# A change to a kernel

A Trainium2 kernel in Tile. Each change is traced through the code before it is run; then its result is given, and at the end why.

## The inputs

From the reference program:

~~~python
kernel_name = 'mk_decoder_preln_d2_seqx_r4_3b2358'
~~~

The reference program's inputs, by name, type and shape:

~~~text
x: float32 [16, 112, 512]
ctx_2048: float32 [16, 375, 512]
mask_BxSx4224_bf0: bool [16, 112, 1056]
L0_attn_weight_qkv: float32 [768, 512]
L0_attn_weight_proj: float32 [512, 512]
L0_xattn_ln_w: float32 [512]
L0_xattn_ln_b: float32 [512]
L0_xattn_wq: float32 [2048, 512]
L0_xattn_wq_scale: float32 []
L0_xattn_q_in_scale: float32 [512]
L0_xattn_wqx: float32 [2048, 512]
L0_xattn_wqx_scale: float32 []
L0_xattn_qx_in_scale: float32 [512]
L0_xattn_wk: float32 [1024, 512]
L0_xattn_wk_scale: float32 []
L0_xattn_k_in_scale: float32 [512]
L0_xattn_wv: float32 [1024, 512]
L0_xattn_wv_scale: float32 []
L0_xattn_v_in_scale: float32 [512]
L0_xattn_w_kv_x: float32 [2048, 512]
L0_xattn_qln_w: float32 [128]
L0_xattn_qln_b: float32 [128]
L0_xattn_kln_w: float32 [128]
L0_xattn_kln_b: float32 [128]
L0_xattn_qxln_w: float32 [128]
L0_xattn_qxln_b: float32 [128]
L0_xattn_kxln_w: float32 [128]
L0_xattn_kxln_b: float32 [128]
L0_xattn_wproj: float32 [512, 4096]
L0_xattn_proj_w_scale: float32 []
L0_xattn_proj_in_scale: float32 []
L0_xattn_proj_smooth: float32 [4096]
L0_ffn_gate_w: float32 [512, 8]
L0_ffn_w1: float32 [8, 512, 448]
L0_ffn_w2: float32 [8, 448, 512]
L0_ffn_w3: float32 [8, 512, 448]
L0_ffn_sw1: float32 [512, 448]
L0_ffn_sw2: float32 [448, 512]
L0_ffn_sw3: float32 [512, 448]
L0_ffn_expert_bias: float32 [8]
L1_attn_Wq: float32 [512, 512]
L1_attn_bq: float32 [512]
L1_attn_Wk: float32 [512, 512]
L1_attn_bk: float32 [512]
L1_attn_Wv: float32 [512, 512]
L1_attn_bv: float32 [512]
L1_attn_Wo: float32 [512, 512]
L1_attn_bo: float32 [512]
L1_xattn_wq: float32 [512, 512]
L1_xattn_wk: float32 [512, 512]
L1_xattn_wv: float32 [512, 512]
L1_xattn_wo: float32 [512, 512]
L1_ffn_W_up: float32 [2048, 512]
L1_ffn_W_gate: float32 [2048, 512]
L1_ffn_W_down: float32 [512, 2048]
~~~

## The kernel

This version passes the check below. Parts that the changes do not touch are left out, as marked.

~~~python
import math
from contextlib import ExitStack
import concourse.bass as bass
import concourse.tile as tile
from concourse import mybir
from concourse._compat import with_exitstack
from concourse.masks import make_identity
F32 = mybir.dt.float32
BF16 = mybir.dt.bfloat16
U16 = mybir.dt.uint16
AF = mybir.ActivationFunctionType
ALU = mybir.AluOpType
AX = mybir.AxisListType
PSUM = bass.MemoryType.PSUM
DRAM = bass.MemoryType.DRAM
P = 128
B, S, D = 16, 112, 512
SC = 375
CC = 125
NCH = 3
KC = D // P
GB = 4
NB = B // GB
NT = GB * S
E, HID = 8, 448
HC = 112
FQ = 4
SLOTS, SLOT = 4, 6144
NEG = -1.0e30
EPS = 1e-5
ROUND = 1.5 * 2.0**23
FP8_MAX = 448.0
V_LNW, V_LNB, V_INS, V_QLN, V_KLN, V_QXLN, V_KXLN, V_SMOOTH, V_BQ, V_BK, V_END = (
    0, 4, 8, 24, 26, 28, 30, 32, 64, 68, 72,
)
S_WQ, S_WK, S_WV, S_WQX, S_PIN, S_PW, S_END = 0, 1, 2, 3, 4, 5, 6
def bc(ap, shape):
    return ap.to_broadcast(shape)
class Ctx:
    pass
def chunks(slot, at, c, n, rows=P):
    return slot[:rows, at : at + c * n].rearrange("p (c n) -> p c n", c=c)
def row_stats(k, rows, t):
    nc, n = k.nc, len(rows)
    st = k.small.tile([t, n, 6], F32, tag="bn_st", name="bn_st")
    mv = k.small.tile([t, n, 2], F32, tag="bn_mv", name="bn_mv")
    rs = k.small.tile([t, n], F32, tag="bn_rs", name="bn_rs")
    for i, r in enumerate(rows):
        nc.vector.bn_stats(st[:, i, :], r)
        nc.vector.bn_aggr(mv[:, i, :], st[:, i, :])
    nc.scalar.activation(rs, mv[:, :, 1], AF.Sqrt, bias=k.eps[:t])
    nc.vector.reciprocal(rs, rs)
    return mv, rs
def normalize(k, dst, src, mv, rs, i):
    k.nc.vector.tensor_scalar(
        dst, src, mv[:, i, 0:1], rs[:, i : i + 1], ALU.subtract, ALU.mult
    )
def transposed(k, src, t):
    ps = k.psum.tile([P, KC, t], F32, tag="tr", name="ps_xt", bufs=2)
    for c in range(KC):
        k.nc.tensor.transpose(ps[:, c, :], src[:, c * P : (c + 1) * P], k.ident[:t, :t])
    return ps
def block_xt(k, wk, rows, t):
    nc = k.nc
    xt = wk.tile([P, KC, len(rows) * t], F32, tag="xt", name="xt", bufs=2)
    mv, rs = row_stats(k, rows, t)
    for i, r in enumerate(rows):
        xn = wk.tile([t, D], F32, tag="xn", name="xn", bufs=2)
        normalize(k, xn, r, mv, rs, i)
        nc.scalar.copy(xt[:, :, i * t : (i + 1) * t], transposed(k, xn, t))
    return xt
def softmax_rows(k, wk, ps, t, n, kk, scale, mask):
    nc = k.nc
    sc = wk.tile([t, n, kk], F32, tag="sm_s", name="sm_s", bufs=3)
    mx = k.small.tile([t, n], F32, tag="sm_m", name="sm_m")
    sm = k.small.tile([t, n], F32, tag="sm_d", name="sm_d")
# ... lines 77 to 80 left out
        src, scale = sc, 1.0
    else:
        src = ps
    nc.vector.tensor_reduce(mx, src, AX.X, ALU.max)
    nc.vector.tensor_tensor(sc, src, bc(mx.unsqueeze(2), [t, n, kk]), ALU.subtract)
    nc.scalar.activation(sc, sc, AF.Exp, scale=scale)
# ... lines 87 to 90 left out
def narrow_heads(k, wk, xt, t, ng, qw, q_evac, kw, k_evac, v_of, scale, mask):
    nc, n = k.nc, ng * t
    at = wk.tile([P, KC, GB * t], F32, tag="at", name="at", bufs=2)
    for g in range(KC):
        qp = k.psum.tile([P, 512], F32, tag="mm", name="ps_q", bufs=3)
# ... lines 96 to 99 left out
        qt = wk.tile([P, GB * t], F32, tag="qt", name="qt", bufs=2)
        q_evac(qt[:, :n], qp[:, :n], g)
        kp = k.psum.tile([P, 512], F32, tag="mm", name="ps_k", bufs=3)
# ... lines 103 to 113 left out
        for i in range(ng):
            tok = slice(i * t, (i + 1) * t)
            ps = k.psum.tile([t, 4, t], F32, tag="sc", name="ps_s", bufs=2)
            nc.tensor.matmul(ps, qt[:, tok], kd[:, :, tok], start=True, stop=True)
            pr = softmax_rows(k, wk, ps, t, 4, t, scale, mask)
            pt = k.psum.tile([t, 4, t], F32, tag="tr", name="ps_pt", bufs=2)
            for j in range(4):
                nc.tensor.transpose(pt[:, j, :], pr[:, j, :], k.ident[:t, :t])
            ptt = wk.tile([t, 4, t], F32, tag="ptt", name="ptt", bufs=2)
            nc.scalar.copy(ptt, pt)
            av = k.psum.tile([P, t], F32, tag="acc", name="ps_av", bufs=1)
# ... lines 125 to 131 left out
def out_rows(k, at, w, i, t, nk=KC):
    po = k.psum.tile([t, D], F32, tag="mm", name="ps_o", bufs=3)
    for c in range(nk):
        k.nc.tensor.matmul(
            po, at[:, c, i * t : (i + 1) * t], w[:, c, :], start=c == 0, stop=c == nk - 1
        )
    return po
def diagonals(k, pool, n):
    k.diag, k.n_diag = [], 0
    for i in range(2):
        kd = pool.tile([P, 4, n], F32, tag=f"kd{i}", name=f"kd{i}")
        k.nc.gpsimd.memset(kd, 0.0)
        k.diag.append(kd)
def stage_attn0(k):
    nc, slot = k.nc, k.slots["attn0", 0]
# ... lines 147 to 150 left out
    with k.tc.tile_pool(name="s1", bufs=1) as wk:
        mask = wk.tile([P, P], F32, tag="mask", name="mask")
# ... lines 153 to 162 left out
        diagonals(k, wk, GB * P)
        def keep(dst, src, *_):
            nc.scalar.copy(dst, src)
        def keep_k(dst, src, g, j):
            (nc.vector.tensor_copy if j % 2 else nc.scalar.copy)(dst, src)
        total = B * S // P
        rows = [k.x_rows[:, i, :] for i in range(total)]
        for i, row in enumerate(rows):
            nc.scalar.dma_start(out=row, in_=k.a["x_sb"][i * P : (i + 1) * P, :])
        for t0 in range(0, total, GB):
            ng = min(GB, total - t0)
            xt = block_xt(k, wk, rows[t0 : t0 + ng], P)
            vn = wk.tile([P, GB, P], F32, tag="vn", name="vn", bufs=2)
            for i in range(ng):
                pv = k.psum.tile([P, P], F32, tag="mm", name="ps_v", bufs=3)
# ... lines 178 to 198 left out
def load_residual(k):
    rows = k.x_dram.rearrange("(s b) d -> b s d", b=B)
    for b in range(B):
        k.nc.sync.dma_start(out=k.x[:, b, :], in_=rows[b])
def to_fp8(k, y, m, t):
    nc = k.nc
    nc.vector.tensor_scalar(y, y, FP8_MAX, -FP8_MAX, ALU.min, ALU.max)
    nc.vector.tensor_scalar(m.bitcast(U16), y.bitcast(U16), 0x7F80, None, ALU.bitwise_and)
    nc.vector.tensor_scalar(m, m, 2.0**-6, 1.5 * 2.0**20, ALU.max, ALU.mult)
    nc.vector.tensor_tensor(t, y, m, ALU.add)
    nc.vector.tensor_tensor(t, t, m, ALU.subtract)
def head_norm(k, wk, x, t, n):
    nc = k.nc
    mean = k.small.tile([t, n], F32, tag=f"hn_m{n}", name="hn_m")
    var = k.small.tile([t, n], F32, tag=f"hn_v{n}", name="hn_v")
    sq = wk.tile([t, n, P], F32, tag="sq", name="sq", bufs=1)
# ... lines 215 to 221 left out
    nc.gpsimd.tensor_tensor(x, x, bc(var.unsqueeze(2), [t, n, P]), ALU.mult)
def scaled_shift(k, dst, src, at):
    k.nc.scalar.activation(
        dst, src, AF.Identity, bias=k.vec[:, at + 1 : at + 2], scale=k.vec[:, at : at + 1]
    )
def project_heads(k, wk, av, acc, wp, h0, first, last):
    nc = k.nc
    y = wk.tile([P, 4, S], BF16, tag="cat_y", name="cat_y", bufs=2)
    m = wk.tile([P, 4, S], BF16, tag="cat_m", name="cat_m", bufs=2)
    t = wk.tile([P, 4, S], F32, tag="cat_t", name="cat_t", bufs=2)
    nc.vector.tensor_tensor(
        y, av, bc(k.r_smooth[:, h0 : h0 + 4].unsqueeze(2), [P, 4, S]), ALU.mult
    )
    to_fp8(k, y, m, t)
    for h in range(4):
        nc.tensor.matmul(
            acc, t[:, h, :], wp[:, h, :], start=first and h == 0, stop=last and h == 3
        )
def add_scaled(k, b, acc):
    k.nc.vector.scalar_tensor_tensor(
        k.x[:, b, :], acc, k.c_proj[:S], k.x[:, b, :], ALU.mult, ALU.add
    )
def stage_fp8_self(k):
    nc = k.nc
    slots = [k.slots["self", q] for q in range(4)]
    with k.tc.tile_pool(name="s2a", bufs=1) as wk:
        for b in range(B):
            z = k.x[:, b, :]
            for i in range(2):
                mv, rs = row_stats(k, [z], S)
                xn = wk.tile([S, D], F32, tag=f"xn{i}", name=f"xn{i}", bufs=2)
# ... lines 253 to 255 left out
            ln = wk.tile([P, KC, S], F32, tag="ln", name="ln", bufs=2)
# ... lines 257 to 260 left out
            y = wk.tile(sh, BF16, tag="xq_y", name="xq_y")
            m = wk.tile(sh, BF16, tag="xq_m", name="xq_m")
            xq = wk.tile(sh, F32, tag="xq", name="xq", bufs=2)
# ... lines 264 to 268 left out
            acc = k.psum.tile([S, D], F32, tag="acc", name="ps_acc", bufs=1)
            for q in range(4):
# ... lines 271 to 274 left out
                qk = wk.tile([S, 6, P], F32, tag="qk", name="qk", bufs=2)
                v = wk.tile([S, 2, P], F32, tag="v", name="v", bufs=2)
                pq = k.psum.tile([S, 512], F32, tag="mm", name="ps_q", bufs=3)
# ... lines 278 to 283 left out
                pkv = k.psum.tile([S, 4, P], F32, tag="mm", name="ps_kv", bufs=3)
# ... lines 285 to 297 left out
                qt = wk.tile([P, 4, S], F32, tag="qt", name="qt", bufs=2)
                kt = wk.tile([P, 2, S], F32, tag="kt", name="kt", bufs=2)
                for dst, h0, n, at in ((qt, 0, 4, V_QLN), (kt, 4, 2, V_KLN)):
                    ps = k.psum.tile([P, n, S], F32, tag="tr", name="ps_t", bufs=2)
# ... lines 302 to 304 left out
                ps = k.psum.tile([S, 4, S], F32, tag="sc", name="ps_s", bufs=2)
# ... lines 306 to 310 left out
                pt = k.psum.tile([S, 4, S], F32, tag="tr", name="ps_pt", bufs=2)
                for h in range(4):
                    nc.tensor.transpose(pt[:, h, :], pr[:, h, :], k.ident[:S, :S])
                ptt = wk.tile([S, 4, S], F32, tag="ptt", name="ptt", bufs=2)
                nc.scalar.copy(ptt, pt)
                av = k.psum.tile([P, 4, S], F32, tag="mm", name="ps_av", bufs=3)
# ... lines 317 to 325 left out
def exp_rows(k, dst, src, scale, sums):
    nc, t = k.nc, dst.shape[0]
    mx = k.small.tile([t, 1], F32, tag="ex_m", name="ex_m", bufs=4)
    nc.vector.tensor_reduce(mx, src, AX.X, ALU.max)
    nc.vector.tensor_scalar(mx, mx, -scale, None, ALU.mult)
    nc.scalar.activation(dst, src, AF.Exp, bias=mx, scale=scale, accum_out=sums)
def stage_fp8_cross(k):
    nc = k.nc
    slots = [k.slots["cross", q] for q in range(4)]
    scale = 1.0 / math.sqrt(P)
    with k.tc.tile_pool(name="s2b", bufs=1) as wk:
        for b in range(B):
            xq = wk.tile([P, KC, S], F32, tag="xq", name="xq", bufs=2)
            nc.sync.dma_start(out=xq, in_=k.xqx_dram[b])
            ct = wk.tile([P, KC, SC], F32, tag="ct", name="ct", bufs=2)
            nc.sync.dma_start(out=ct, in_=k.a["ctx_t"][b])
            acc = k.psum.tile([S, D], F32, tag="acc", name="ps_acc", bufs=1)
            for q in range(4):
# ... lines 344 to 346 left out
                qn = wk.tile([S, 4, P], F32, tag="qn", name="qn", bufs=2)
                kn = wk.tile([CC, 2 * NCH, P], F32, tag="kn", name="kn", bufs=2)
                vn = wk.tile([CC, NCH, 2, P], F32, tag="vn", name="vn", bufs=2)
                pq = k.psum.tile([S, 512], F32, tag="mm", name="ps_q", bufs=3)
# ... lines 351 to 356 left out
                for ch in range(NCH):
                    pkv = k.psum.tile([CC, 4, P], F32, tag="mm", name="ps_kv", bufs=3)
# ... lines 359 to 367 left out
                qt = wk.tile([P, 4, S], F32, tag="qt", name="qt", bufs=2)
                ps = k.psum.tile([P, 4, S], F32, tag="tr", name="ps_t", bufs=2)
# ... lines 370 to 372 left out
                kt = wk.tile([P, 2, SC], F32, tag="kt", name="kt", bufs=2)
                for g in range(2):
                    ps = k.psum.tile([P, NCH, CC], F32, tag="tr", name="ps_t", bufs=2)
# ... lines 376 to 380 left out
                sums = k.small.tile([S, 4], F32, tag="cx_s", name="cx_s")
                heads = []
                for h in range(4):
                    ps = k.psum.tile([S, SC], F32, tag="sc", name="ps_s", bufs=2)
                    nc.tensor.matmul(ps, qt[:, h, :], kt[:, h // 2, :], start=True, stop=True)
                    pr = wk.tile([S, SC], F32, tag="pr", name="pr", bufs=6)
                    exp_rows(k, pr, ps, scale, sums[:, h : h + 1])
                    heads.append(pr)
                nc.vector.reciprocal(sums, sums)
                for h in range(4):
                    nc.vector.tensor_scalar(
                        heads[h], heads[h], sums[:, h : h + 1], None, ALU.mult
                    )
                ptt = wk.tile([CC, NCH, 4, S], F32, tag="ptt", name="ptt", bufs=1)
                for ch in range(NCH):
                    pt = k.psum.tile([CC, 4, S], F32, tag="tr", name="ps_pt", bufs=2)
                    for h in range(4):
                        nc.tensor.transpose(
                            pt[:, h, :], heads[h][:, ch * CC : (ch + 1) * CC], k.ident[:S, :S]
                        )
                    nc.scalar.copy(ptt[:, ch], pt)
                av = k.psum.tile([P, 4, S], F32, tag="mm", name="ps_av", bufs=3)
                for g in range(2):
                    for ch in range(NCH):
# ... lines 405 to 408 left out
                        )
                project_heads(k, wk, av, acc, wp, 16 + 4 * q, q == 0, q == 3)
                if b == B - 1:
                    load_next(k)
            add_scaled(k, b, acc)
def gates(k, wk, xts, gt):
    nc = k.nc
    gw = wk.tile([P, KC, E], F32, tag="gw", name="gw")
    nc.sync.dma_start(out=gw, in_=k.a["L0_ffn_gate_w"].rearrange("(c p) e -> p c e", p=P))
    bias = wk.tile([S, E], F32, tag="gbias", name="gbias")
    nc.sync.dma_start(out=bias, in_=k.a["gate_bias"].partition_broadcast(S))
    sh = [S, B, E]
    new = lambda n: wk.tile(sh, F32, tag=n, name=n)
    one = lambda n: wk.tile([S, B], F32, tag=n, name=n)
    io, s, bs, eq, c, sel = (new(f"g_{n}") for n in ("io", "s", "bs", "eq", "c", "sel"))
    m, d = one("g_m"), one("g_d")
    nc.gpsimd.iota(
        io, pattern=[[0, B], [1, E]], base=0, channel_multiplier=0,
        allow_small_or_imprecise_dtypes=True,
    )
    ps = k.psum.tile(sh, F32, tag="acc", name="ps_g", bufs=1)
    for b in range(B):
        for c4 in range(KC):
            nc.tensor.matmul(
                ps[:, b, :], xts[:, c4, b * S : (b + 1) * S], gw[:, c4, :],
                start=c4 == 0, stop=c4 == KC - 1,
            )
    wide = lambda v: bc(v.unsqueeze(2), sh)
    nc.vector.tensor_reduce(m, ps, AX.X, ALU.max)
    nc.vector.tensor_tensor(s, ps, wide(m), ALU.subtract)
    nc.scalar.activation(s, s, AF.Exp)
    nc.vector.tensor_reduce(d, s, AX.X, ALU.add)
    nc.vector.reciprocal(d, d)
    nc.vector.tensor_tensor(s, s, wide(d), ALU.mult)
    nc.vector.tensor_tensor(bs, s, bc(bias.unsqueeze(1), sh), ALU.add)
    for i in range(2):
        nc.vector.tensor_reduce(m, bs, AX.X, ALU.max)
        nc.vector.tensor_tensor(eq, bs, wide(m), ALU.is_equal)
        nc.vector.scalar_tensor_tensor(c, eq, -64.0, io, ALU.mult, ALU.add)
        nc.vector.tensor_reduce(d, c, AX.X, ALU.min)
        nc.vector.tensor_tensor(eq, c, wide(d), ALU.is_equal)
        if i == 0:
            nc.vector.tensor_copy(sel, eq)
            nc.vector.scalar_tensor_tensor(bs, eq, NEG, bs, ALU.mult, ALU.add)
        else:
            nc.vector.tensor_tensor(sel, sel, eq, ALU.add)
    nc.vector.tensor_tensor(s, s, sel, ALU.mult)
    for g in range(NB):
        pt = k.psum.tile([E, NT], F32, tag="tr", name="ps_gt", bufs=2)
        for i in range(GB):
            nc.tensor.transpose(
                pt[:, i * S : (i + 1) * S], s[:, g * GB + i, :], k.ident[:S, :S]
            )
        nc.vector.tensor_copy(gt[:, g * NT : (g + 1) * NT], pt)
def stage_moe(k):
    nc = k.nc
    with k.tc.tile_pool(name="s3", bufs=1) as wk:
        xt = wk.tile([P, KC, B * S], F32, tag="xts", name="xts")
        for g in range(NB):
            rows = [k.x[:, g * GB + i, :] for i in range(GB)]
            mv, rs = row_stats(k, rows, S)
            for i in range(GB):
                b = g * GB + i
                xn = wk.tile([S, D], F32, tag="xn", name="xn", bufs=2)
                normalize(k, xn, rows[i], mv, rs, i)
                nc.scalar.copy(xt[:, :, b * S : (b + 1) * S], transposed(k, xn, S))
        pick = wk.tile([E, E, P], F32, tag="pick", name="pick")
        nc.gpsimd.memset(pick, 1.0)
        nc.gpsimd.affine_select(
            out=pick, in_=pick, pattern=[[-1, E], [0, P]], compare_op=ALU.is_equal, fill=0.0,
            base=0, channel_multiplier=1,
        )
        gt = wk.tile([E, B * S], F32, tag="gt", name="gt")
        for e in range(-1, E):
            slot = k.slots["expert", e]
            if e == 0:
                gates(k, wk, xt, gt)
            w1 = chunks(slot, 0, KC, HID)
            w3 = chunks(slot, KC * HID, KC, HID)
            w2 = chunks(slot, 2 * KC * HID, 4, D, HC)
            for g in range(NB):
                tok = slice(g * NT, (g + 1) * NT)
                xs = xt[:, :, tok]
                if e >= 0:
                    pg = k.psum.tile([P, NT], F32, tag="acc", name="ps_pg", bufs=1)
                    nc.tensor.matmul(pg, pick[:, e, :], gt[:, tok], start=True, stop=True)
                    xs = wk.tile([P, KC, NT], F32, tag="xs", name="xs", bufs=2)
                    nc.vector.tensor_tensor(
                        xs, xt[:, :, tok], bc(pg.unsqueeze(1), [P, KC, NT]), ALU.mult
                    )
                h = wk.tile([HC, 4, NT], F32, tag="h", name="h", bufs=2)
                for f in range(4):
                    cols = slice(f * HC, (f + 1) * HC)
                    p1 = k.psum.tile([HC, NT], F32, tag="sc", name="ps_1", bufs=2)
                    p3 = k.psum.tile([HC, NT], F32, tag="tr", name="ps_3", bufs=2)
                    for pp, w in ((p1, w1), (p3, w3)):
                        for c in range(KC):
                            nc.tensor.matmul(
                                pp, w[:, c, cols], xs[:, c, :], start=c == 0, stop=c == 3
                            )
                    sl = wk.tile([HC, NT], F32, tag="xn", name="sl", bufs=2)
                    nc.scalar.activation(sl, p1, AF.Silu)
                    nc.vector.tensor_tensor(h[:, f, :], sl, p3, ALU.mult)
                for i in range(GB):
                    b = g * GB + i
                    po = out_rows(k, h, w2, i, S, 4)
                    nc.vector.tensor_tensor(k.x[:, b, :], k.x[:, b, :], po, ALU.add)
            load_next(k)
def stage_attn1(k):
    nc = k.nc
    wq, wkk = (chunks(k.slots["attn1", 0], 2048 * i, KC, D) for i in range(2))
    wv, wo = (chunks(k.slots["attn1", 1], 2048 * i, KC, D) for i in range(2))
    root = 1.0 / math.sqrt(math.sqrt(32.0))
    with k.tc.tile_pool(name="s4", bufs=1) as wk:
        mask = wk.tile([S, S], F32, tag="mask", name="mask")
        nc.gpsimd.memset(mask, 0.0)
        nc.gpsimd.affine_select(
            out=mask, in_=mask, pattern=[[-1, S]], compare_op=ALU.is_ge, fill=NEG,
            base=0, channel_multiplier=1,
        )
        rows = wk.tile([S, 2, D], F32, tag="rows", name="rows")
        nc.sync.dma_start(out=rows, in_=k.a["attn1_rows"].partition_broadcast(S))
        diagonals(k, wk, NT)
        def q_evac(dst, src, g):
            nc.vector.tensor_scalar(
                dst, src, k.vec[:, V_BQ + g : V_BQ + g + 1], root, ALU.add, ALU.mult
            )
        def k_evac(dst, src, g, j):
            bias = k.vec[32 * j : 32 * j + 32, V_BK + g : V_BK + g + 1]
            nc.vector.tensor_scalar(dst, src, bias, root, ALU.add, ALU.mult)
        for g in range(NB):
            xt = block_xt(k, wk, [k.x[:, g * GB + i, :] for i in range(GB)], S)
            vn = wk.tile([S, GB, D], F32, tag="vn", name="vn")
            for i in range(GB):
                pv = out_rows(k, xt, wv, i, S)
                nc.vector.tensor_tensor(vn[:, i, :], pv, rows[:, 0, :], ALU.add)
            at = narrow_heads(
                k, wk, xt, S, GB,
                lambda c, h: wq[:, c, h * P : (h + 1) * P], q_evac,
                lambda c, h: wkk[:, c, h * P : (h + 1) * P], k_evac,
                lambda i, h, j: vn[:, i, h * P + 32 * j : h * P + 32 * j + 32],
                1.0, mask,
            )
            for i in range(GB):
                b = g * GB + i
                po = out_rows(k, at, wo, i, S)
                ob = wk.tile([S, D], F32, tag="ob", name="ob", bufs=2)
                nc.vector.tensor_tensor(ob, po, rows[:, 1, :], ALU.add)
                nc.gpsimd.tensor_tensor(k.x[:, b, :], k.x[:, b, :], ob, ALU.add)
    load_next(k)
    load_next(k)
def stage_cross1(k):
# ... lines 561 to 563 left out
    scale = 1.0 / math.sqrt(D)
    with k.tc.tile_pool(name="s5", bufs=1) as wk:
        for g in range(NB):
            xt = block_xt(k, wk, [k.x[:, g * GB + i, :] for i in range(GB)], S)
            qt = wk.tile([P, KC, NT], F32, tag="qt", name="qt")
            kt = wk.tile([P, KC, NT], F32, tag="kt", name="kt")
            for n, (dst, w) in enumerate(((qt, wq), (kt, wkk))):
                for f in range(KC):
                    pp = k.psum.tile([P, NT], F32, tag="mm", name="ps_p", bufs=3)
# ... lines 573 to 580 left out
            for i in range(GB):
                b = g * GB + i
                tok = slice(i * S, (i + 1) * S)
                ct = wk.tile([P, KC, SC], F32, tag="ct", name="ct", bufs=2)
                nc.sync.dma_start(out=ct, in_=k.a["ctx_t"][b])
                cn = wk.tile([CC, NCH, D], F32, tag="cn", name="cn", bufs=2)
# ... lines 587 to 589 left out
                vn = wk.tile([S, D], F32, tag="vn", name="vn", bufs=2)
                nc.scalar.copy(vn, out_rows(k, xt, wv, i, S))
                ps = k.psum.tile([S, SC + S], F32, tag="sc", name="ps_s", bufs=2)
# ... lines 593 to 600 left out
                pr = wk.tile([S, SC + S], F32, tag="pr", name="pr", bufs=2)
                sums = k.small.tile([S, 1], F32, tag="c1_s", name="c1_s")
# ... lines 603 to 605 left out
                pt = k.psum.tile([CC, 4, S], F32, tag="tr", name="ps_pt", bufs=2)
# ... lines 607 to 611 left out
                ptt = wk.tile([CC, 4, S], F32, tag="ptt", name="ptt", bufs=2)
                nc.scalar.copy(ptt[:, :NCH, :], pt[:, :NCH, :])
                nc.vector.tensor_copy(ptt[:S, NCH, :], pt[:S, NCH, :])
                av = k.psum.tile([P, KC, S], F32, tag="acc", name="ps_av", bufs=1)
# ... lines 616 to 624 left out
                at = wk.tile([P, KC, S], F32, tag="at", name="at", bufs=2)
# ... lines 626 to 629 left out
def stage_ffn(k):
    nc = k.nc
    slots = [k.slots["ffn", q] for q in range(FQ)]
    with k.tc.tile_pool(name="s6", bufs=1) as wk:
        sums = wk.tile([P, 3, FQ], F32, tag="sums", name="sums")
# ... lines 635 to 639 left out
        tot = wk.tile([P, 3], F32, tag="tot", name="tot")
        nc.vector.tensor_reduce(tot, sums, AX.X, ALU.add)
        ones = wk.tile([P, P], F32, tag="ones", name="ones")
        nc.gpsimd.memset(ones, 1.0)
        pt = k.psum.tile([P, 3], F32, tag="acc", name="ps_tot", bufs=1)
        nc.tensor.matmul(pt, ones, tot, start=True, stop=True)
        sc = wk.tile([P, 3], F32, tag="scale", name="scale")
        rc = wk.tile([P, 3], F32, tag="rscale", name="rscale")
        nc.vector.tensor_scalar(sc, pt, 1.0 / (4 * D * D), 1e-8, ALU.mult, ALU.add)
        nc.vector.reciprocal(rc, sc)
        def ternary(q, m):
            w = slots[q][:, 2048 * m : 2048 * (m + 1)]
            t = wk.tile([P, 2048], F32, tag="tern", name="tern", bufs=2)
            nc.vector.tensor_scalar(t, w, rc[:, m : m + 1], ROUND, ALU.mult, ALU.add)
            nc.vector.tensor_scalar(t, t, ROUND, 1.0, ALU.subtract, ALU.min)
            nc.vector.tensor_scalar(t, t, -1.0, sc[:, m : m + 1], ALU.max, ALU.mult)
            nc.gpsimd.tensor_tensor(t, t, w, ALU.subtract)
            nc.gpsimd.tensor_tensor(w, w, t, ALU.add)
        for g in range(NB):
            xt = block_xt(k, wk, [k.x[:, g * GB + i, :] for i in range(GB)], S)
            hs = []
            for q in range(FQ):
# ... lines 662 to 666 left out
                h = wk.tile([P, 4, NT], F32, tag="h", name="h", bufs=5)
                for f in range(4):
                    cols = slice(f * P, (f + 1) * P)
                    pu = k.psum.tile([P, NT], F32, tag="sc", name="ps_u", bufs=2)
                    pg = k.psum.tile([P, NT], F32, tag="tr", name="ps_g", bufs=2)
                    for pp, w in ((pu, wu), (pg, wg)):
                        for c in range(KC):
                            nc.tensor.matmul(
                                pp, w[:, c, cols], xt[:, c, :], start=c == 0, stop=c == 3
                            )
                    sl = wk.tile([P, NT], F32, tag="sl", name="sl", bufs=2)
                    nc.scalar.activation(sl, pu, AF.Silu)
                    nc.vector.tensor_tensor(h[:, f, :], sl, pg, ALU.mult)
                hs.append(h)
            if g == 0:
                for q in range(FQ):
                    ternary(q, 2)
            for i in range(GB):
                b = g * GB + i
                po = k.psum.tile([S, D], F32, tag="mm", name="ps_o", bufs=3)
                for q in range(FQ):
                    wd = chunks(slots[q], 4096, 4, D)
                    for f in range(4):
                        nc.tensor.matmul(
                            po, hs[q][:, f, i * S : (i + 1) * S], wd[:, f, :],
                            start=q == 0 and f == 0, stop=q == FQ - 1 and f == 3,
                        )
                xo = wk.tile([S, D], F32, tag="xo", name="xo", bufs=2)
                nc.vector.tensor_tensor(xo, po, k.x[:, b, :], ALU.add)
                nc.sync.dma_start(out=k.out[b], in_=xo)
def load_next(k):
    if not k.loads:
        return
    what, i = k.loads.pop(0)
    if what == "expert":
        pre, at = ("L0_ffn_w", i) if i >= 0 else ("L0_ffn_sw", slice(None))
        w1, w2, w3 = (k.a[f"{pre}{n}"][at] for n in (1, 2, 3))
        parts = [
            w1.rearrange("(c p) n -> p c n", p=P),
            w3.rearrange("(c p) n -> p c n", p=P),
            w2.rearrange("(c p) n -> p c n", p=HC),
        ]
    else:
        w = k.a[f"{what}_w"][i]
        n = w.shape[-1]
        parts = [w[:, at : min(at + 2048, n)] for at in range(0, n, 2048)]
    slot = k.wpool.tile([P, SLOT], F32, tag="slot", name=f"w_{what}", bufs=SLOTS)
    at = 0
    for src in parts:
        rows, n = src.shape[0], src.free_size()
        dst = slot[:rows, at : at + n]
        if len(src.shape) == 3:
            dst = dst.rearrange("p (c n) -> p c n", c=src.shape[1])
        k.nc.sync.dma_start(out=dst, in_=src)
        at += n
    k.slots[what, i] = slot
LOADS = (
    [("attn0", 0)]
    + [("self", q) for q in range(4)]
    + [("cross", q) for q in range(4)]
    + [("expert", e) for e in range(-1, E)]
    + [(what, i) for what in ("attn1", "cross1") for i in range(2)]
    + [("ffn", q) for q in range(FQ)]
)
STAGES = (
# ... lines 732 to 735 left out
def program(ctx: ExitStack, tc: tile.TileContext, a, out):
    nc = tc.nc
    k = Ctx()
    k.tc, k.nc, k.a, k.out, k.slots, k.loads = tc, nc, a, out, {}, list(LOADS)
    const = ctx.enter_context(tc.tile_pool(name="const", bufs=1))
    k.wpool = ctx.enter_context(tc.tile_pool(name="weights", bufs=1))
    k.small = ctx.enter_context(tc.tile_pool(name="small", bufs=3))
    k.psum = ctx.enter_context(tc.tile_pool(name="psum", bufs=1, space=PSUM))
    dram = ctx.enter_context(tc.tile_pool(name="dram", bufs=1, space=DRAM))
    k.x_dram = dram.tile([B * S, D], F32, tag="x_dram", name="x_dram")
    k.xqx_dram = dram.tile([B, P, KC, S], F32, tag="xqx_dram", name="xqx_dram")
    k.ident = const.tile([P, P], F32, tag="ident", name="ident")
    make_identity(nc, k.ident)
    k.eps = const.tile([P, 1], F32, tag="eps", name="eps")
    nc.gpsimd.memset(k.eps, EPS)
    k.vec = const.tile([P, V_END], F32, tag="vec", name="vec")
    nc.scalar.dma_start(out=k.vec, in_=a["vecs"])
    k.scal = const.tile([P, S_END], F32, tag="scal", name="scal")
    nc.scalar.dma_start(out=k.scal, in_=a["scalars"].partition_broadcast(P))
    k.r_ins = const.tile([P, 16], F32, tag="r_ins", name="r_ins")
    nc.vector.reciprocal(k.r_ins, k.vec[:, V_INS : V_INS + 16])
    k.r_smooth = const.tile([P, 32], F32, tag="r_smooth", name="r_smooth")
    nc.vector.reciprocal(k.r_smooth, k.vec[:, V_SMOOTH : V_SMOOTH + 32])
    k.c_proj = const.tile([P, 1], F32, tag="c_proj", name="c_proj")
    nc.vector.tensor_tensor(
        k.c_proj, k.scal[:, S_PIN : S_PIN + 1], k.scal[:, S_PW : S_PW + 1], ALU.mult
    )
    k.x_rows = const.tile([P, B, D], F32, tag="x", name="x")
    k.x = k.x_rows[:S]
    for _ in range(SLOTS):
        load_next(k)
    for stage in STAGES:
        stage(k)
def laid_out(i):
    import numpy as np
    c = np.ascontiguousarray
    def kxm(w):
        n, kk = w.shape
        return w.T.reshape(kk // P, P, n).transpose(1, 0, 2)
    def pack(*parts):
        return np.concatenate([w.reshape(P, -1) for w in parts], axis=1)
    qkv = i["L0_attn_weight_qkv"].reshape(4, 192, D)
    q0, k0, v0 = (qkv[:, lo:hi].reshape(-1, D) for lo, hi in ((0, 128), (128, 160), (160, 192)))
    wkv, wproj = i["L0_xattn_w_kv_x"], i["L0_xattn_wproj"]
    up, gate, down = (i[f"L1_ffn_W_{n}"] for n in ("up", "gate", "down"))
    def four(w, q):
        n = w.shape[0] // 4
        return w[n * q : n * (q + 1)]
    def self_w(q):
        return pack(
            kxm(four(i["L0_xattn_wq"], q)), kxm(four(i["L0_xattn_wk"], q)),
            kxm(four(i["L0_xattn_wv"], q)), kxm(wproj[:, 512 * q : 512 * (q + 1)]),
        )
    def cross_w(q):
        kv = np.concatenate([four(wkv[:1024], q), four(wkv[1024:], q)])
        at = 2048 + 512 * q
        return pack(kxm(four(i["L0_xattn_wqx"], q)), kxm(kv), kxm(wproj[:, at : at + 512]))
    def ffn_w(q):
        return pack(kxm(four(up, q)), kxm(four(gate, q)), kxm(down[:, 512 * q : 512 * (q + 1)]))
    cols = [i["L0_xattn_ln_w"], i["L0_xattn_ln_b"]]
    cols += [i[f"L0_xattn_{n}_in_scale"] for n in ("q", "k", "v", "qx")]
    cols += [i[f"L0_xattn_{n}ln_{x}"] for n in ("q", "k", "qx", "kx") for x in "wb"]
    cols += [i["L0_xattn_proj_smooth"], i["L1_attn_bq"], i["L1_attn_bk"]]
    scalars = ("wq_scale", "wk_scale", "wv_scale", "wqx_scale", "proj_in_scale", "proj_w_scale")
    got = {
        "x_sb": i["x"].transpose(1, 0, 2).reshape(B * S, D),
        "ctx_2048": i["ctx_2048"],
        "ctx_t": i["ctx_2048"].transpose(0, 2, 1).reshape(B, KC, P, SC).transpose(0, 2, 1, 3),
        "attn0_w": pack(kxm(q0), kxm(k0), kxm(v0), kxm(i["L0_attn_weight_proj"]))[None],
        "self_w": np.stack([self_w(q) for q in range(4)]),
        "cross_w": np.stack([cross_w(q) for q in range(4)]),
        "ffn_w": np.stack([ffn_w(q) for q in range(FQ)]),
        "vecs": np.concatenate([v.reshape(-1, P).T for v in cols], axis=1),
        "scalars": np.stack([i[f"L0_xattn_{n}"].reshape(()) for n in scalars])[None],
        "gate_bias": i["L0_ffn_expert_bias"][None],
        "attn1_rows": np.stack([i["L1_attn_bv"], i["L1_attn_bo"]])[None],
    }
    for what, names in (("attn1", "Wq Wk Wv Wo"), ("cross1", "wq wk wv wo")):
        w = [kxm(i[f"L1_{what.replace('cross', 'xattn')[:-1]}_{n}"]) for n in names.split()]
        got[f"{what}_w"] = np.stack([pack(*w[:2]), pack(*w[2:])])
    for n in ("gate_w", "w1", "w2", "w3", "sw1", "sw2", "sw3"):
        got[f"L0_ffn_{n}"] = i[f"L0_ffn_{n}"]
    return {n: c(v) for n, v in got.items()}
def kernel(**inputs):
    import numpy as np
    import concourse.bacc as bacc
    from concourse.bass_utils import run_bass_kernel_spmd
    arrays = laid_out({n: np.asarray(v) for n, v in inputs.items()})
    nc = bacc.Bacc("TRN2", target_bir_lowering=False, num_devices=1)
    a = {
        n: nc.dram_tensor(f"in_{n}", v.shape, mybir.dt.from_np(v.dtype), kind="ExternalInput").ap()
        for n, v in arrays.items()
    }
    out = nc.dram_tensor("out", (B, S, D), F32, kind="ExternalOutput").ap()
    with tile.TileContext(nc) as tc:
        program(tc, a, out)
    r = run_bass_kernel_spmd(nc, [{f"in_{n}": v for n, v in arrays.items()}], core_ids=[0])
    return r.results[0]["out"]
~~~

## The check

Each version is built for the chip and then run in the instruction-level simulator with its race detector on. The run must end, and the outputs must be finite and agree with the reference within bounds. A version can fail by a data race, a semaphore race, a deadlock, NaN or inf, wrong values, a read of memory that it has not written, or a refusal by the build. The simulator fills memory that was never written with NaN and refuses most reads of bytes that still belong to an earlier tile. Tile gives a tile its slot at its first write; tiles of one tag take their slots in the order in which the code first writes them, while other ready work may be reordered; a deadlock over slots is found when the kernel is built. The race detector takes semaphore waits and drains, with what follows from them, as order. Queue order serves between TensorE's matmuls and transposes, except in the row-tile case below; on another engine it does not order a compute instruction's write after an earlier compute instruction's read, whatever the distance. It also counts as data races, when nothing orders them, two engines on one PSUM bank and 32-partition quadrant, reads included; two matmuls from different row tiles of one tiling mode into one bank and quadrant; and two Pool instructions in which different Q7 cores both read or both write the same 16 partitions, the cores being counted from each operand's start partition. A wait on an engine's compute instruction covers its earlier compute instructions. Most reads of SBUF or PSUM bytes last written under another tensor's name are refused, padding included.

## Change 1, to the kernel above

~~~diff
--- before.py
+++ after.py
@@ -8,6 +8,7 @@
 F32 = mybir.dt.float32
 BF16 = mybir.dt.bfloat16
 U16 = mybir.dt.uint16
+I32 = mybir.dt.int32
 AF = mybir.ActivationFunctionType
 ALU = mybir.AluOpType
 AX = mybir.AxisListType
@@ -24,6 +25,8 @@
 NT = GB * S
 E, HID = 8, 448
 HC = 112
+MW = 2 * KC * HID + 4 * D
+MT = (2 * B * S + E * (P - 1)) // P
 FQ = 4
 SLOTS, SLOT = 4, 6144
 NEG = -1.0e30
@@ -411,7 +414,7 @@
                 if b == B - 1:
                     load_next(k)
             add_scaled(k, b, acc)
-def gates(k, wk, xts, gt):
+def gates(k, wk, xts):
     nc = k.nc
     gw = wk.tile([P, KC, E], F32, tag="gw", name="gw")
     nc.sync.dma_start(out=gw, in_=k.a["L0_ffn_gate_w"].rearrange("(c p) e -> p c e", p=P))
@@ -420,7 +423,7 @@
     sh = [S, B, E]
     new = lambda n: wk.tile(sh, F32, tag=n, name=n)
     one = lambda n: wk.tile([S, B], F32, tag=n, name=n)
-    io, s, bs, eq, c, sel = (new(f"g_{n}") for n in ("io", "s", "bs", "eq", "c", "sel"))
+    io, s, bs, c = (new(f"g_{n}") for n in ("io", "s", "bs", "c"))
     m, d = one("g_m"), one("g_d")
     nc.gpsimd.iota(
         io, pattern=[[0, B], [1, E]], base=0, channel_multiplier=0,
@@ -441,25 +444,187 @@
     nc.vector.reciprocal(d, d)
     nc.vector.tensor_tensor(s, s, wide(d), ALU.mult)
     nc.vector.tensor_tensor(bs, s, bc(bias.unsqueeze(1), sh), ALU.add)
+    hot, gate = [], []
     for i in range(2):
         nc.vector.tensor_reduce(m, bs, AX.X, ALU.max)
-        nc.vector.tensor_tensor(eq, bs, wide(m), ALU.is_equal)
-        nc.vector.scalar_tensor_tensor(c, eq, -64.0, io, ALU.mult, ALU.add)
+        nc.vector.tensor_tensor(c, bs, wide(m), ALU.is_equal)
+        nc.vector.scalar_tensor_tensor(c, c, -64.0, io, ALU.mult, ALU.add)
         nc.vector.tensor_reduce(d, c, AX.X, ALU.min)
+        eq, g = new(f"g_eq{i}"), one(f"g_g{i}")
         nc.vector.tensor_tensor(eq, c, wide(d), ALU.is_equal)
         if i == 0:
-            nc.vector.tensor_copy(sel, eq)
             nc.vector.scalar_tensor_tensor(bs, eq, NEG, bs, ALU.mult, ALU.add)
-        else:
-            nc.vector.tensor_tensor(sel, sel, eq, ALU.add)
-    nc.vector.tensor_tensor(s, s, sel, ALU.mult)
-    for g in range(NB):
-        pt = k.psum.tile([E, NT], F32, tag="tr", name="ps_gt", bufs=2)
-        for i in range(GB):
-            nc.tensor.transpose(
-                pt[:, i * S : (i + 1) * S], s[:, g * GB + i, :], k.ident[:S, :S]
-            )
-        nc.vector.tensor_copy(gt[:, g * NT : (g + 1) * NT], pt)
+        nc.vector.tensor_tensor(c, s, eq, ALU.mult)
+        nc.vector.tensor_reduce(g, c, AX.X, ALU.add)
+        hot.append(eq)
+        gate.append(g)
+    return hot, gate
+def prefix(k, wk, x, n, tag):
+    step, i = 1, 0
+    while step < n:
+        y = wk.tile(list(x.shape), F32, tag=f"{tag}{i % 2}", name=tag)
+        k.nc.vector.tensor_copy(y[:, :step], x[:, :step])
+        k.nc.vector.tensor_tensor(y[:, step:], x[:, step:], x[:, : n - step], ALU.add)
+        x, step, i = y, 2 * step, i + 1
+    return x
+def routes(k, wk, hot, gate):
+    nc = k.nc
+    sh = [S, B, E]
+    new = lambda n, shape, dt=F32: wk.tile(shape, dt, tag=n, name=n)
+    sel = new("g_c", sh)
+    nc.vector.tensor_tensor(sel, hot[0], hot[1], ALU.add)
+    lower, ones = new("lower", [S, S]), new("ones", [S, S])
+    nc.gpsimd.memset(ones, 1.0)
+    nc.gpsimd.affine_select(
+        out=lower, in_=ones, pattern=[[1, S]], compare_op=ALU.is_gt, fill=0.0,
+        base=0, channel_multiplier=-1,
+    )
+    within = k.psum.tile(sh, F32, tag="acc", name="ps_w", bufs=1)
+    nc.tensor.matmul(within, lower, sel, start=True, stop=True)
+    rank = new("g_s", sh)
+    nc.vector.tensor_copy(rank, within)
+    per_b = k.psum.tile(sh, F32, tag="acc", name="ps_b", bufs=1)
+    nc.tensor.matmul(per_b, ones, sel, start=True, stop=True)
+    tot = new("g_tot", sh)
+    nc.vector.tensor_copy(tot, per_b)
+    cum = prefix(k, wk, tot, B, "g_cum")
+    nc.vector.tensor_tensor(rank[:, 1:], rank[:, 1:], cum[:, : B - 1], ALU.add)
+    steps = new("g_st", [S, B])
+    nc.gpsimd.iota(
+        steps, pattern=[[P, B]], base=0, channel_multiplier=0, allow_small_or_imprecise_dtypes=True
+    )
+    over = new("g_over", [S, E, B])
+    nc.vector.tensor_tensor(
+        over, bc(cum[:, B - 1].unsqueeze(2), [S, E, B]), bc(steps.unsqueeze(1), [S, E, B]),
+        ALU.is_gt,
+    )
+    nt = new("g_nt", [S, E])
+    nc.vector.tensor_reduce(nt, over, AX.X, ALU.add)
+    end = prefix(k, wk, nt, E, "g_end")
+    first = new("g_first", [S, E])
+    nc.vector.tensor_tensor(first, end, nt, ALU.subtract)
+    tiles = new("g_ti", [S, MT])
+    nc.gpsimd.iota(
+        tiles, pattern=[[1, MT]], base=0, channel_multiplier=0, allow_small_or_imprecise_dtypes=True
+    )
+    past = new("g_past", [1, MT, E])
+    nc.vector.tensor_tensor(
+        past, bc(tiles[:1].unsqueeze(2), [1, MT, E]), bc(end[:1].unsqueeze(1), [1, MT, E]), ALU.is_ge
+    )
+    exp_f, exp_i = new("g_ef", [1, MT]), new("g_ei", [1, MT], I32)
+    nc.vector.tensor_reduce(exp_f, past, AX.X, ALU.add)
+    nc.vector.tensor_scalar(exp_i, exp_f, E - 1.0, None, ALU.min)
+    lane = new("g_lane", [S, P])
+    nc.gpsimd.iota(
+        lane, pattern=[[1, P]], base=0, channel_multiplier=0, allow_small_or_imprecise_dtypes=True
+    )
+    token = new("g_tok", [S, B])
+    nc.gpsimd.iota(
+        token, pattern=[[S, B]], base=0, channel_multiplier=1, allow_small_or_imprecise_dtypes=True
+    )
+    tab = k.psum.tile([P, 2, MT], F32, tag="acc", name="ps_tab", bufs=1)
+    slots = []
+    for i in range(2):
+        r, f, t, pos = (new(f"g_{n}{i}", [S, B]) for n in "rftp")
+        w = new("g_bs", sh)
+        nc.vector.tensor_tensor(w, hot[i], rank, ALU.mult)
+        nc.vector.tensor_reduce(r, w, AX.X, ALU.add)
+        nc.vector.tensor_tensor(w, hot[i], bc(first.unsqueeze(1), sh), ALU.mult)
+        nc.vector.tensor_reduce(f, w, AX.X, ALU.add)
+        nc.vector.tensor_scalar(t, r, -63.5, 1.0 / P, ALU.add, ALU.mult)
+        nc.vector.tensor_scalar(t, t, ROUND, ROUND, ALU.add, ALU.subtract)
+        nc.vector.scalar_tensor_tensor(pos, t, -float(P), r, ALU.mult, ALU.add)
+        nc.vector.tensor_tensor(t, t, f, ALU.add)
+        slot = new(f"g_slot{i}", [S, B], I32)
+        nc.vector.scalar_tensor_tensor(slot, t, float(P), pos, ALU.mult, ALU.add)
+        slots.append(slot)
+        what = new(f"g_what", [S, B, 2, MT])
+        at = what[:, :, 0, :]
+        nc.vector.tensor_tensor(
+            at, bc(t.unsqueeze(2), [S, B, MT]), bc(tiles.unsqueeze(1), [S, B, MT]), ALU.is_equal
+        )
+        for n, v in ((1, gate[i]), (0, token)):
+            nc.vector.tensor_tensor(
+                what[:, :, n, :], at, bc(v.unsqueeze(2), [S, B, MT]), ALU.mult
+            )
+        for g in range(NB):
+            place = wk.tile([S, GB, P], F32, tag="place", name="place", bufs=2)
+            nc.vector.tensor_tensor(
+                place, bc(pos[:, g * GB : (g + 1) * GB].unsqueeze(2), [S, GB, P]),
+                bc(lane.unsqueeze(1), [S, GB, P]), ALU.is_equal,
+            )
+            for j in range(GB):
+                b = g * GB + j
+                nc.tensor.matmul(
+                    tab, place[:, j, :], what[:, b], start=i == 0 and b == 0,
+                    stop=i == 1 and b == B - 1,
+                )
+    idx, weight = new("g_idx", [P, MT], I32), new("g_w", [P, MT])
+    nc.vector.tensor_copy(idx, tab[:, 0, :])
+    nc.vector.tensor_copy(weight, tab[:, 1, :])
+    return idx, weight, slots, exp_i
+def gather(k, dst, src, idx):
+    k.nc.gpsimd.indirect_dma_start(
+        out=dst, out_offset=None, in_=src, in_offset=bass.IndirectOffsetOnAxis(ap=idx, axis=0)
+    )
+def moe_weights(slot):
+    return (
+        chunks(slot, 0, KC, HID), chunks(slot, KC * HID, KC, HID),
+        chunks(slot, 2 * KC * HID, 4, D, HC),
+    )
+def shared_expert(k, wk, xt, g):
+    nc = k.nc
+    w1, w3, w2 = moe_weights(k.slots["shared", 0])
+    tok = slice(g * NT, (g + 1) * NT)
+    hs = []
+    for f in range(4):
+        cols = slice(f * HC, (f + 1) * HC)
+        p1 = k.psum.tile([HC, NT], F32, tag="sc", name="ps_1", bufs=2)
+        p3 = k.psum.tile([HC, NT], F32, tag="mm", name="ps_3", bufs=3)
+        for pp, w in ((p1, w1), (p3, w3)):
+            for c in range(KC):
+                nc.tensor.matmul(pp, w[:, c, cols], xt[:, c, tok], start=c == 0, stop=c == 3)
+        sl = wk.tile([P, NT], F32, tag="sl", name="sl", bufs=2)
+        h = wk.tile([P, NT], F32, tag="h", name="h", bufs=5)
+        nc.scalar.activation(sl[:HC], p1, AF.Silu)
+        nc.vector.tensor_tensor(h[:HC], sl[:HC], p3, ALU.mult)
+        hs.append(h)
+    for i in range(GB):
+        b = g * GB + i
+        po = k.psum.tile([S, D], F32, tag="mm", name="ps_o", bufs=3)
+        for f in range(4):
+            nc.tensor.matmul(
+                po, hs[f][:HC, i * S : (i + 1) * S], w2[:, f, :], start=f == 0, stop=f == 3
+            )
+        nc.vector.tensor_tensor(k.x[:, b, :], k.x[:, b, :], po, ALU.add)
+def expert_tile(k, wk, j, slot, idx, weight):
+    nc = k.nc
+    w1, w3, w2 = moe_weights(slot)
+    xg = wk.tile([P, D], F32, tag="row", name="xg", bufs=5)
+    gather(k, xg, k.xn_dram, idx[:, j : j + 1])
+    xt = wk.tile([P, KC, P], F32, tag="xgt", name="xgt", bufs=2)
+    nc.scalar.copy(xt, transposed(k, xg, P))
+    p1 = k.psum.tile([P, HID], F32, tag="sc", name="ps_1", bufs=2)
+    p3 = k.psum.tile([P, HID], F32, tag="mm", name="ps_3", bufs=3)
+    for pp, w in ((p1, w1), (p3, w3)):
+        for c in range(KC):
+            nc.tensor.matmul(pp, xt[:, c, :], w[:, c, :], start=c == 0, stop=c == 3)
+    gate = weight[:, j : j + 1]
+    sl = wk.tile([P, HID], F32, tag="sl", name="sl", bufs=2)
+    h = wk.tile([P, HID], F32, tag="h", name="h", bufs=5)
+    nc.scalar.activation(sl, p1, AF.Silu, scale=gate)
+    nc.vector.scalar_tensor_tensor(h, p3, gate, sl, ALU.mult, ALU.mult)
+    ps = k.psum.tile([HC, 4, P], F32, tag="tr", name="ps_ht", bufs=2)
+    for f in range(4):
+        nc.tensor.transpose(ps[:, f, :], h[:, f * HC : (f + 1) * HC], k.ident)
+    ht = wk.tile([HC, 4, P], F32, tag="ht", name="ht", bufs=2)
+    nc.vector.tensor_copy(ht, ps)
+    po = k.psum.tile([P, D], F32, tag="mm", name="ps_y", bufs=3)
+    for f in range(4):
+        nc.tensor.matmul(po, ht[:, f, :], w2[:, f, :], start=f == 0, stop=f == 3)
+    y = wk.tile([P, D], F32, tag="row", name="y", bufs=5)
+    nc.scalar.copy(y, po)
+    nc.scalar.dma_start(out=k.y_dram[j * P : (j + 1) * P, :], in_=y)
 def stage_moe(k):
     nc = k.nc
     with k.tc.tile_pool(name="s3", bufs=1) as wk:
@@ -469,51 +634,33 @@
             mv, rs = row_stats(k, rows, S)
             for i in range(GB):
                 b = g * GB + i
-                xn = wk.tile([S, D], F32, tag="xn", name="xn", bufs=2)
+                xn = wk.tile([P, D], F32, tag="row", name="xn", bufs=5)[:S]
                 normalize(k, xn, rows[i], mv, rs, i)
+                nc.scalar.dma_start(out=k.xn_dram[b * S : (b + 1) * S, :], in_=xn)
                 nc.scalar.copy(xt[:, :, b * S : (b + 1) * S], transposed(k, xn, S))
-        pick = wk.tile([E, E, P], F32, tag="pick", name="pick")
-        nc.gpsimd.memset(pick, 1.0)
-        nc.gpsimd.affine_select(
-            out=pick, in_=pick, pattern=[[-1, E], [0, P]], compare_op=ALU.is_equal, fill=0.0,
-            base=0, channel_multiplier=1,
-        )
-        gt = wk.tile([E, B * S], F32, tag="gt", name="gt")
-        for e in range(-1, E):
-            slot = k.slots["expert", e]
-            if e == 0:
-                gates(k, wk, xt, gt)
-            w1 = chunks(slot, 0, KC, HID)
-            w3 = chunks(slot, KC * HID, KC, HID)
-            w2 = chunks(slot, 2 * KC * HID, 4, D, HC)
-            for g in range(NB):
-                tok = slice(g * NT, (g + 1) * NT)
-                xs = xt[:, :, tok]
-                if e >= 0:
-                    pg = k.psum.tile([P, NT], F32, tag="acc", name="ps_pg", bufs=1)
-                    nc.tensor.matmul(pg, pick[:, e, :], gt[:, tok], start=True, stop=True)
-                    xs = wk.tile([P, KC, NT], F32, tag="xs", name="xs", bufs=2)
-                    nc.vector.tensor_tensor(
-                        xs, xt[:, :, tok], bc(pg.unsqueeze(1), [P, KC, NT]), ALU.mult
-                    )
-                h = wk.tile([HC, 4, NT], F32, tag="h", name="h", bufs=2)
-                for f in range(4):
-                    cols = slice(f * HC, (f + 1) * HC)
-                    p1 = k.psum.tile([HC, NT], F32, tag="sc", name="ps_1", bufs=2)
-                    p3 = k.psum.tile([HC, NT], F32, tag="tr", name="ps_3", bufs=2)
-                    for pp, w in ((p1, w1), (p3, w3)):
-                        for c in range(KC):
-                            nc.tensor.matmul(
-                                pp, w[:, c, cols], xs[:, c, :], start=c == 0, stop=c == 3
-                            )
-                    sl = wk.tile([HC, NT], F32, tag="xn", name="sl", bufs=2)
-                    nc.scalar.activation(sl, p1, AF.Silu)
-                    nc.vector.tensor_tensor(h[:, f, :], sl, p3, ALU.mult)
-                for i in range(GB):
-                    b = g * GB + i
-                    po = out_rows(k, h, w2, i, S, 4)
-                    nc.vector.tensor_tensor(k.x[:, b, :], k.x[:, b, :], po, ALU.add)
+        hot, gate = gates(k, wk, xt)
+        idx, weight, slots, expert = routes(k, wk, hot, gate)
+        for g in range(NB // 2):
+            shared_expert(k, wk, xt, g)
+        k.order = [n for n in range(SLOTS) if n != k.order[k.turn]]
+        for j in range(MT):
+            e = nc.sync.value_load(expert[:, j : j + 1], min_val=0, max_val=E - 1)
+            slot = new_slot(k, "expert")
+            nc.sync.dma_start(
+                out=slot[:, : MW], in_=k.a["moe_w"][bass.ds(e, 1)].rearrange("o p n -> (o p) n")
+            )
+            expert_tile(k, wk, j, slot, idx, weight)
+        for g in range(NB // 2, NB):
+            shared_expert(k, wk, xt, g)
+        for _ in range(3):
             load_next(k)
+        k.order, k.turn = [n for n in range(SLOTS) if n not in k.order] + k.order, -1
+        for b in range(B):
+            for slot in slots:
+                y = wk.tile([P, D], F32, tag="row", name="yg", bufs=5)[:S]
+                gather(k, y, k.y_dram, slot[:, b : b + 1])
+                nc.vector.tensor_tensor(k.x[:, b, :], k.x[:, b, :], y, ALU.add)
+        load_next(k)
 def stage_attn1(k):
     nc = k.nc
     wq, wkk = (chunks(k.slots["attn1", 0], 2048 * i, KC, D) for i in range(2))
@@ -694,37 +841,28 @@
                 xo = wk.tile([S, D], F32, tag="xo", name="xo", bufs=2)
                 nc.vector.tensor_tensor(xo, po, k.x[:, b, :], ALU.add)
                 nc.sync.dma_start(out=k.out[b], in_=xo)
+def new_slot(k, what):
+    k.turn = (k.turn + 1) % len(k.order)
+    return k.wpool.tile([P, SLOT], F32, tag=f"slot{k.order[k.turn]}", name=f"w_{what}")
 def load_next(k):
     if not k.loads:
         return
     what, i = k.loads.pop(0)
-    if what == "expert":
-        pre, at = ("L0_ffn_w", i) if i >= 0 else ("L0_ffn_sw", slice(None))
-        w1, w2, w3 = (k.a[f"{pre}{n}"][at] for n in (1, 2, 3))
-        parts = [
-            w1.rearrange("(c p) n -> p c n", p=P),
-            w3.rearrange("(c p) n -> p c n", p=P),
-            w2.rearrange("(c p) n -> p c n", p=HC),
-        ]
-    else:
-        w = k.a[f"{what}_w"][i]
-        n = w.shape[-1]
-        parts = [w[:, at : min(at + 2048, n)] for at in range(0, n, 2048)]
-    slot = k.wpool.tile([P, SLOT], F32, tag="slot", name=f"w_{what}", bufs=SLOTS)
+    w = k.a[f"{what}_w"][i]
+    n = w.shape[-1]
+    parts = [w[:, at : min(at + 2048, n)] for at in range(0, n, 2048)]
+    slot = new_slot(k, what)
     at = 0
     for src in parts:
-        rows, n = src.shape[0], src.free_size()
-        dst = slot[:rows, at : at + n]
-        if len(src.shape) == 3:
-            dst = dst.rearrange("p (c n) -> p c n", c=src.shape[1])
-        k.nc.sync.dma_start(out=dst, in_=src)
+        n = src.shape[1]
+        k.nc.sync.dma_start(out=slot[:, at : at + n], in_=src)
         at += n
     k.slots[what, i] = slot
 LOADS = (
     [("attn0", 0)]
     + [("self", q) for q in range(4)]
     + [("cross", q) for q in range(4)]
-    + [("expert", e) for e in range(-1, E)]
+    + [("shared", 0)]
     + [(what, i) for what in ("attn1", "cross1") for i in range(2)]
     + [("ffn", q) for q in range(FQ)]
 )
@@ -737,12 +875,15 @@
     nc = tc.nc
     k = Ctx()
     k.tc, k.nc, k.a, k.out, k.slots, k.loads = tc, nc, a, out, {}, list(LOADS)
+    k.order, k.turn = list(range(SLOTS)), -1
     const = ctx.enter_context(tc.tile_pool(name="const", bufs=1))
     k.wpool = ctx.enter_context(tc.tile_pool(name="weights", bufs=1))
     k.small = ctx.enter_context(tc.tile_pool(name="small", bufs=3))
     k.psum = ctx.enter_context(tc.tile_pool(name="psum", bufs=1, space=PSUM))
     dram = ctx.enter_context(tc.tile_pool(name="dram", bufs=1, space=DRAM))
     k.x_dram = dram.tile([B * S, D], F32, tag="x_dram", name="x_dram")
+    k.xn_dram = dram.tile([B * S, D], F32, tag="xn_dram", name="xn_dram")
+    k.y_dram = dram.tile([MT * P, D], F32, tag="y_dram", name="y_dram")
     k.xqx_dram = dram.tile([B, P, KC, S], F32, tag="xqx_dram", name="xqx_dram")
     k.ident = const.tile([P, P], F32, tag="ident", name="ident")
     make_identity(nc, k.ident)
@@ -813,8 +954,13 @@
     for what, names in (("attn1", "Wq Wk Wv Wo"), ("cross1", "wq wk wv wo")):
         w = [kxm(i[f"L1_{what.replace('cross', 'xattn')[:-1]}_{n}"]) for n in names.split()]
         got[f"{what}_w"] = np.stack([pack(*w[:2]), pack(*w[2:])])
-    for n in ("gate_w", "w1", "w2", "w3", "sw1", "sw2", "sw3"):
-        got[f"L0_ffn_{n}"] = i[f"L0_ffn_{n}"]
+    def expert_w(w1, w3, w2):
+        w2 = np.pad(w2.reshape(4, HC, D).transpose(1, 0, 2), ((0, P - HC), (0, 0), (0, 0)))
+        return pack(kxm(w1.T), kxm(w3.T), w2)
+    w1, w2, w3, sw1, sw2, sw3 = (i[f"L0_ffn_{n}"] for n in ("w1", "w2", "w3", "sw1", "sw2", "sw3"))
+    got["L0_ffn_gate_w"] = i["L0_ffn_gate_w"]
+    got["shared_w"] = expert_w(sw1, sw3, sw2)[None]
+    got["moe_w"] = np.stack([expert_w(w1[e], w3[e], w2[e]) for e in range(E)])
     return {n: c(v) for n, v in got.items()}
 def kernel(**inputs):
     import numpy as np
~~~

### Trace

**1. The diff, hunk by hunk.**
- Constants: I32, `MW` = 2·4·448+4·512 = 5632, `MT` = (3584+1016)//128 = 35.
- `gates` returns two one-hots and two gate vectors instead of filling `gt`.
- New `prefix` and `routes`: many `g_*` tiles, PSUM tag `acc`, a place matmul into `tab`.
- New `gather`, `moe_weights`, `shared_expert`, `expert_tile`: PSUM tags `sc`, `mm`, `tr`; SBUF tags `row`, `sl`, `h`, `xgt`, `ht`.
- `stage_moe`: shared on g=0,1, 35 expert tiles, shared on g=2,3, three loads, combine, one load.
- `new_slot`: four tags `slot0..slot3` of one buffer each, picked by `k.order`/`k.turn`. `load_next` uses it.
- `LOADS`: nine expert entries become one `("shared", 0)`.
- `program`: `order`, `turn`, `xn_dram`, `y_dram`. `laid_out`: packed `shared_w`, `moe_w`, padded to 128 rows.

**2. Routing arithmetic.** Tile count: the sum of ceil(n_e/128) is at most floor((3584+8·127)/128) = 35, which equals MT. For rank r, `t` rounds (r−63.5)/128: r=0 gives −0.496, so 0; r=127 gives 0.496, so 0; r=128 gives 0.504, so 1. `pos` is then r−128t. `lower` keeps elements where column minus partition is above 0, so the matmul counts earlier tokens. `cum[:, :B-1]` adds earlier batches. `first` = `end` − `nt`. The slot is 128·(first+t)+pos, at most 4479. These numbers close.

**3. `prefix` buffers.** For B=16 the steps are 1, 2, 4, 8 on tags `g_cum0`, `g_cum1`, `g_cum0`, `g_cum1`. The third tile takes the slot of the first, whose last reads come while the second is written. Each one is fully written by its copy and its add. Nothing is read before it is written.

**4. `tab` accumulation.** It has 70 fp32 columns in one bank, `start` only on i=0, b=0, and 32 matmuls of the same shape. Only that first one clears the bits, which fits what the Trainium skill states of an accumulation group. Unassigned positions sum to index 0 and weight 0, so the gather reads token 0 and yields zeros. All 4480 rows of `y_dram` are written by the 35 tiles before the combine gathers them.

**5. Operands.** `silu(gate·p1)·(gate·p3)` matches the old scaling of the inputs. `scalar_tensor_tensor` reads p3 from PSUM and `sl` from SBUF, a single PSUM tensor. The indirect DMA is issued from GpSimd. The padded w2 lets `slot[:, : MW]` be written on all 128 partitions, and `moe_weights` reads columns below 5632.

**6. Space, in bytes per partition.**
- Weights: 4·24576 = 98304.
- Constants: 32768 + 1088 = 33856.
- s3: `xts` 28672, `row` 10240, `xgt` 4096, `sl` 3584, `h` 8960, `ht` 4096, `place` 4096, `what` 4480, other small tiles about 9900; about 78100 in all.
- `small`: about 1600, though some tags are in left-out lines.

The sum is about 211900 against about 212,800. It is tight but appears to fit; the omitted tags prevent an exact close.

**7. Which loads have happened when `stage_moe` begins?** `program` calls `load_next` four times. Some calls in attn0 and self are left out, so the count must come from printed lines. `slots = [k.slots["cross", q] for q in range(4)]` stands at the top of `stage_fp8_cross`, on a plain dictionary. `("cross", 3)` is entry 9 of `LOADS`, so at least nine loads precede it. Then, inside the q loop, stand `if b == B - 1:` and `load_next(k)`: four more calls at b=15. At least 13 loads therefore precede `stage_moe`.

Under the old list, loads 10 to 13 were experts −1, 0, 1, 2. Under the new list they are `shared 0`, `attn1 0`, `attn1 1`, `cross1 0`.

**8. Slots at that point, with 13 loads.** `turn` counts from −1 modulo 4: attn0 → 0; self → 1,2,3,0; cross → 1,2,3,0; shared → slot1; attn1 0 → slot2; attn1 1 → slot3; cross1 0 → slot0. So `turn` = 0.

The line `k.order = [n for n in range(SLOTS) if n != k.order[k.turn]]` excludes the slot loaded last. Is that the shared expert's slot? It is not: it excludes slot0, holding `cross1 0`, and leaves [1, 2, 3].

**9. First trips of the expert loop.** `new_slot` with turn 0:
- j=0: turn 1, `order[1]` = 2, tag `slot2`, holding `attn1 0`.
- j=1: turn 2, `slot3`, holding `attn1 1`.
- j=2: turn 0, `slot1`, holding `shared`.
- j=34, the last: turn (0+35)%3 = 2, `slot3`.

Each tag has one buffer, since `wpool` is opened with `bufs=1`. The DMA of j=0 into `slot2` is the new tile's first write, so it needs the slot back from `w_attn1`.

**10. Can `attn1 0` be released first?** Its readers are in `stage_attn1`: `wq, wkk = (chunks(k.slots["attn1", 0], 2048 * i, KC, D) ...)`, and `k.slots` still names the old tile. Those projections multiply `xt`, built by `block_xt` from `k.x`. `k.x` is changed before that by the combine, `nc.vector.tensor_tensor(k.x[:, b, :], k.x[:, b, :], y, ALU.add)`, with `y` gathered from `y_dram`. `y_dram` is written by `expert_tile`, whose matmuls read the very slot that j=0 waits to fill.

The cycle is: expert weights j=0 → release of `attn1 0` → attn1 matmuls → `k.x` after the combine → `y_dram` → expert tile 0 → expert weights j=0. Every edge but the release is a data dependence, so no reordering escapes it.

**11. A second cycle on `slot1`.** j=2 needs `shared` released, which waits for `shared_expert` with g=2,3. Their `ps_1` tiles of tag `sc` come after those of the expert tiles and must be first written in that order. This closes a cycle by itself as well.

**12. Does an unseen load count rescue it?** More than 13 loads would pull in still later weights, or hit slots that are in use; fewer would fail the dictionary lookup of step 7. The four slots cannot all be free for experts. The calls in the left-out stages therefore do not change the finding.

**13. Weighing.** The routing arithmetic holds on paper. Space is a near miss with about 1 KB to spare. The slot cycle is certain on every schedule and is found when the kernel is built, before any value is computed. The expected failure is a deadlock over the weight slots: the expert loop assumes that `shared` was the last load, while the cross stage has already prefetched attn1 and cross1 weights.

Verdict before the run: it deadlocks (chance of passing: 4 in 100).

### Result

The version deadlocked.

~~~text
DeadlockException: Deadlock detected!
Tile w_ffn_19857 (needed by I-19858, InstDMACopy from kernel.py::858) is waiting for a slot of tag 'slot0' of pool 'weights' (bufs=1); all of that tag's slots are held by w_cross1_17127.
Tile w_expert_17750 (needed by I-17751, InstDMACopy from kernel.py::649) is waiting for a slot of tag 'slot2' of pool 'weights' (bufs=1); all of that tag's slots are held by w_attn1_16835.
If the tiles on a line above must be live at the same time, raise bufs= for their tag or give some of them another tag.
  line 976, in kernel: with tile.TileContext(nc) as tc:
~~~

## Trying a fix

Steps 8 to 10 found it: `w_expert_17750` is the j=0 load into `slot2`, held by prefetched `w_attn1_16835`; `w_ffn_19857` waits on `w_cross1_17127` in `slot0`. The cross stage must prefetch only `shared`, and the handover after the expert loop must reuse slots oldest first.

~~~diff
--- before.py
+++ after.py
@@ -412,5 +412,5 @@
                         )
                 project_heads(k, wk, av, acc, wp, 16 + 4 * q, q == 0, q == 3)
-                if b == B - 1:
+                if b == B - 1 and q == 0:
                     load_next(k)
             add_scaled(k, b, acc)
@@ -655,5 +655,6 @@
         for _ in range(3):
             load_next(k)
-        k.order, k.turn = [n for n in range(SLOTS) if n not in k.order] + k.order, -1
+        rest = k.order[k.turn + 1 :] + k.order[: k.turn + 1]
+        k.order, k.turn = [n for n in range(SLOTS) if n not in rest] + rest, -1
         for b in range(B):
             for slot in slots:
~~~

With ten loads, `shared` sits in `slot1` and is the one excluded; experts rotate over 0, 2 and 3, whose old tiles are cross weights. Then attn1 takes 2 and 3, cross1 takes 0 and 1, and ffn follows as 2, 3, 0, 1. The 18 loads need two calls in left-out cross1 lines, which is likely. Tight SBUF space and the untested dynamic loads and gathers remain the risk. Chance of passing: 80 in 100.

The patched version passed the check.

The run confirms that the two hunks together build, order and compute correctly; the patched version was not run on a chip. The patch cures the fault for the check and gives up the early prefetch of three later weights at the end of the cross stage. Neither hunk was tested alone. The "must" for the handover was too strong: by the code, the first hunk alone removes the traced cycles, and the old line would then put `ffn 0` in slot0 behind `cross1 0`, a wait and no cycle. The two calls in left-out cross1 lines were a guess.

## Why change 1 failed

The rule comes from the tags: a `slotN` has one buffer, and its next tile is first written only after the last reader of the tile before it, wherever in the code that reader stands. Those readers must therefore not wait, by data or by the order of a tag, for anything that needs the new tile.

The original kernel also made the four calls at the end of the cross stage. What protected it was the list: the four loads were experts, in order of use, in one tag of four buffers, so each new load took the slot of the weights used longest ago. Shortening the expert entries to one `shared` load turned three of those calls into prefetches of weights for stages that run after the combine.

On a chip. The build stops while the instructions are being ordered, so no program exists and nothing reaches a chip.

The trace in hindsight. Steps 7 to 10 decided it and hold: 13 loads, `attn1 0` in slot2, slot0 excluded, and the wait of tile j=0. The holders in the message agree with the load count that step 8 assumed. Step 11's further cycle, `shared` in slot1 awaited by j=2, follows from the code but is not listed in the message; the patched version lacks it, because slot1 is then excluded. Step 6 rested on left-out tags; the patched version has the same tiles and built, so they fit.

To carry over. When a load list is shortened and its slots become separately rotated tags, count the prefetches already issued before the rotation starts and write down which tile each tag holds. In a rotation that excludes only the last-loaded slot, no reader of a tile that another slot still holds may wait, by data or by the order of a tag, directly or through other work, for the tile that takes that slot.
